# A change to a kernel

A Trainium2 kernel in raw Bass. Each change is traced through the code before it is run; then its result is given, and at the end why.

## The inputs

The reference program's inputs, by name, type and shape:

~~~text
x: float32 [8, 256, 256]
ctx_2048: float32 [8, 1601, 256]
mask_BxS2_bk0: bool [8, 1601]
L0_xattn_wq: float32 [256, 2048]
L0_xattn_wk: float32 [256, 512]
L0_xattn_wv: float32 [256, 512]
L0_xattn_wo: float32 [2048, 256]
L0_xattn_wk_ctx: float32 [256, 512]
L0_xattn_wv_ctx: float32 [256, 512]
L0_xattn_q_norm_w: float32 [128]
L0_xattn_k_norm_w: float32 [128]
L0_ffn_gate: float32 [8, 256]
L0_ffn_expert_bias: float32 [8]
L0_ffn_w1: float32 [8, 128, 256]
L0_ffn_w2: float32 [8, 256, 128]
L0_ffn_w3: float32 [8, 128, 256]
L0_ffn_shared_w1: float32 [128, 256]
L0_ffn_shared_w2: float32 [256, 128]
L0_ffn_shared_w3: float32 [128, 256]
L1_ffn_router_w: float32 [256, 8]
L1_ffn_gate_w: float32 [8, 256, 512]
L1_ffn_up_w: float32 [8, 256, 512]
L1_ffn_down_w: float32 [8, 512, 256]
~~~

## The kernel

This version passes the check below. Parts that the changes do not touch are left out, as marked.

~~~python
from collections import namedtuple
from contextlib import ExitStack
import concourse.bass as bass
from concourse import mybir
F32 = mybir.dt.float32
F32R = mybir.dt.float32r
BF16 = mybir.dt.bfloat16
U32 = mybir.dt.uint32
U8 = mybir.dt.uint8
ALU = mybir.AluOpType
ACT = mybir.ActivationFunctionType
AX = mybir.AxisListType
P = 128
B, L, D = 8, 256, 256
T = 1601
NH, NKV, HD = 16, 4, 128
GRP = NH // NKV
DC = D // P
# ... lines 19 to 21 left out
CT = -(-T // P)
# ... lines 23 to 39 left out
    def sem(name):
        sems.append(ctx.enter_context(nc.semaphore(name)))
        return sems[-1]
# ... lines 43 to 86 left out
    sb, _, sem = scope(ctx, nc)
# ... lines 88 to 91 left out
def self_projections(nc, x_sb, x_dram, const_loads, consts_loaded, w_dram, rope_dram, qw_dram, kw_dram, q_dram, k_dram, v_dram,
# ... lines 93 to 95 left out
    with ExitStack() as ctx:
        sb, psum, sem = scope(ctx, nc)
# ... lines 98 to 106 left out
        xn = sb("xn1", [P, 2, D])
        xt_hi = sb("xt1_hi", [P, 2, DC, P], F32R)
        xt_lo = sb("xt1_lo", [P, 2, DC, P], F32R)
# ... lines 110 to 150 left out
        with nc.Block() as block:
# ... lines 152 to 192 left out
            def _(act):
# ... lines 194 to 205 left out
                def high(t):
                    act.wait_ge(xt_ready, t + 1)
                    if t >= 2:
                        act.wait_ge(proj_done, (t - 1) * GRAN)
                        act.wait_ge(v_done, t - 1)
                    nc.scalar.activation(xt_hi[:, t % 2, :, :], ps_x[:, 0:D].rearrange("p (c n) -> p c n", c=DC),
                                         ACT.Copy).then_inc(xt_hi_done, 1)
# ... lines 213 to 260 left out
            def _(dve):
# ... lines 262 to 281 left out
                def low_w(j):
                    cols = slice(j * 512, j * 512 + 512)
                    dve.wait_ge(w_hi_done, j + 1)
                    nc.vector.tensor_tensor(w_lo[:, :, cols], w_raw[:, :, cols], w_hi[:, :, cols].bitcast(F32),
                                            ALU.subtract).then_inc(w_lo_done[j], 1)
# ... lines 287 to 343 left out
            def _(pool):
# ... lines 345 to 350 left out
                def low_w(j):
                    cols = slice(j * 512, j * 512 + 512)
                    pool.wait_ge(w_hi_done, j + 1)
                    nc.gpsimd.tensor_tensor(w_lo[:, :, cols], w_raw[:, :, cols], w_hi[:, :, cols].bitcast(F32),
                                            ALU.subtract).then_inc(w_lo_done[j], 1)
# ... lines 356 to 367 left out
                def low_context(n):
                    if n < C_PIECES:
                        cols = slice(n * 256, n * 256 + 256)
                        pool.wait_ge(w2_hi_done, n + 1)
                        nc.gpsimd.tensor_tensor(w2_lo[:, :, cols], w2_raw[:, :, cols], w2_hi[:, :, cols].bitcast(F32),
                                                ALU.subtract).then_inc(w2_lo_done, 1)
                    else:
                        p = n - C_PIECES
                        pool.wait_ge(c_hi_done, p + 1)
                        nc.gpsimd.tensor_tensor(c_lo[:, p, :, :, :], c_raw[:, p, :, :].rearrange("p t (c n) -> p t c n", c=DC),
                                                c_hi[:, p, :, :, :].bitcast(F32), ALU.subtract).then_inc(c_lo_done, 1)
# ... lines 379 to 452 left out
def context_projections(nc, ctx_dram, kw_dram, wo_dram, q_dram, k_dram, v_dram, r_dram, half, ident, casts, consts_loaded, ones_bf, q_sums, ctx_operands, operands):
# ... lines 454 to 461 left out
    WO_PIECES = 2 * TB
# ... lines 463 to 468 left out
    with ExitStack() as ctx:
        sb, psum, sem = scope(ctx, nc)
# ... lines 471 to 503 left out
        with nc.Block() as block:
            @block.sync
            def _(sp):
                sp.dma_start(kw_col[:, :], kw_dram.rearrange("(p a) -> p a", a=1)).then_inc(kw_loaded, 16)
                sp.dma_start(wo_raw[:, :, :], wo_dram.rearrange("(h p) n -> p h n", p=P)).then_inc(wo_loaded, 16)
                for j in range(TB):
                    sp.sem_inc(k_written[j], 16)
                    sp.sem_inc(v_written[j], 16)
                def body(i):
                    for t in range(TB):
# ... lines 514 to 516 left out
                        sp.sem_inc(store_begun, 1)
# ... lines 518 to 520 left out
                        sp.sem_inc(store_begun, 1)
# ... lines 522 to 544 left out
            def _(act):
                def load(i, p):
                    act.sem_inc(load_begun, 1)
                    act.dma_start(c_raw[:, p % 2, :, :], ctx_dram[bass.ds((i * 2 + p) * 2, 2)].rearrange("t p c n -> p t (c n)")).then_inc(c_loaded[p % 2], 16)
                def high(i, p):
                    j, before = pair_place(i, p)
                    act.wait_ge(c_loaded[j], 16 * (before + 1))
                    if positive((i * 2 + p - 1) * 2):
                        act.wait_ge(v_done, (i * 2 + p - 1) * 2)
                    nc.scalar.activation(c_hi[:, j, :, :, :], c_raw[:, j, :, :].rearrange("p t (c n) -> p t c n", c=DC), ACT.Copy).then_inc(c_hi_done, 1)
# ... lines 555 to 612 left out
            def _(dve):
                def low(i, p):
# ... lines 615 to 618 left out
                    nc.vector.tensor_tensor(c_lo[:, j, :, :, :], c_raw[:, j, :, :].rearrange("p t (c n) -> p t c n", c=DC),
                                            c_hi[:, j, :, :, :].bitcast(F32), ALU.subtract).then_inc(c_lo_done, 1)
# ... lines 621 to 636 left out
                def low_wo(x):
                    heads = slice(x * WO_HEADS, (x + 1) * WO_HEADS)
                    dve.wait_ge(wo_hi_done, x + 1)
                    nc.vector.tensor_tensor(wo_lo[:, heads, :], wo_raw[:, heads, :], wo_hi[:, heads, :].bitcast(F32),
                                            ALU.subtract).then_inc(wo_lo_done, 1)
                def low_operand(n):
                    if n < WO_PIECES:
                        low_wo(n)
                    elif n < WO_PIECES + KQ_PIECES:
                        raw, hi, lo = kq_piece(operands, q0, k0, n - WO_PIECES)
                        dve.wait_ge(kq_hi, n - WO_PIECES + 1)
                        nc.vector.tensor_tensor(lo, raw, hi.bitcast(F32), ALU.subtract).then_inc(kq_lo, 1)
                    else:
                        raw, hi, lo = v_piece(operands, v0, n - WO_PIECES - KQ_PIECES)
                        dve.wait_ge(vv_hi, n - WO_PIECES - KQ_PIECES + 1)
                        nc.vector.tensor_tensor(lo, raw, hi.bitcast(F32), ALU.subtract).then_inc(vv_lo, 1)
# ... lines 653 to 678 left out
            def _(pool):
                def root(i, t):
                    pool.wait_ge(sum_done, i * TB + t + 1)
                    pool.sem_inc(sum_taken, 1)
# ... lines 683 to 753 left out
BODY_IT = 2
BODY_U = BODY_IT * UNITS
SLOTS = 8
PC = 512
PB = 4
RING = 4
KQ_PIECES, V_PIECES = 6, 4
# ... lines 761 to 768 left out
    sb, _, sem = scope(ctx, nc)
    first = [sb(f"{name}_{part}0", shape, F32R) for name, shape in OPERANDS for part in ("hi", "lo")]
# ... lines 771 to 797 left out
def attention(nc, q_dram, k_dram, v_dram, r_dram, x_sb, ident, ident_bf, mask_bf, ctx_operands, operands):
    _, _, _, kq_loaded, v_loaded, wo_hi, wo_lo, first, (kq_hi, kq_lo, vv_hi, vv_lo), _, q_scaled = operands
    with ExitStack() as ctx:
        sb, psum, sem = scope(ctx, nc)
        second = [sb(f"{name}_{part}1", shape, F32R) for name, shape in OPERANDS for part in ("hi", "lo")]
# ... lines 803 to 812 left out
        ps_s = psum("ps_s", [P, 4, PC])
# ... lines 814 to 834 left out
        with nc.Block() as block:
# ... lines 836 to 849 left out
            def _(act):
                def exp(i, n, p):
                    _, qt, _ = head(i, n)
                    lo, hi = score_cols(qt, p)
                    hi = min(hi, NKV_USED)
                    if p == 0:
                        act.wait_ge(neg_max_ready, i * 16 + n + 1)
                    if p == 0:
                        act.wait_ge(sum_ready, i * 16 + n - 1 + 2)
                    else:
                        act.wait_ge(t_ready, T_CREDIT + i * 64 + 8 * (n // 2 - 2) + 2 * p + 2)
                    source = ps_s[:, p, lo - p * PC:hi - p * PC] if p else prob[n % PB][:, lo:hi]
                    nc.scalar.activation(prob[n % PB][:, lo:hi], source, ACT.Exp,
                                         bias=neg_max[:, n % PB:n % PB + 1],
                                         accum_out=piece_sum[:, n % 2, p:p + 1]).then_inc(exp_done, 1)
                def high(i, u, c):
                    k = 8 * u + c
                    qt = (u // 2) % QT
                    bs = [x % 2 for x in blocks_of(qt, c)]
                    cols = slice(bs[0] * 256, bs[-1] * 256 + 256)
                    keys = slice(0, keys_of(blocks_of(qt, c)[-1]))
                    act.wait_ge(t_ready, T_CREDIT + i * 64 + k + 1)
                    act.wait_ge(pv_done, PV_CREDIT + i * 64 + k + 1 - RING)
                    nc.scalar.activation(pt_hi[keys, k % RING, cols], ps_t[keys, k % 2, cols], ACT.Copy).then_inc(hi_done, 1)
# ... lines 874 to 895 left out
                act.sem_inc(o_hi_done, O_CREDIT)
# ... lines 897 to 929 left out
            def _(dve):
                def piece_maximum(i, n, p):
                    _, qt, _ = head(i, n)
                    lo, hi = score_cols(qt, p)
# ... lines 934 to 956 left out
                def low(i, u, c):
# ... lines 958 to 961 left out
                    keys = slice(0, keys_of(blocks_of(qt, c)[-1]))
                    dve.wait_ge(hi_done, i * 64 + k + 1)
                    dve.wait_ge(pv_done, PV_CREDIT + i * 64 + k + 1 - RING)
                    nc.vector.tensor_tensor(pt_lo[keys, k % RING, cols], ps_t[keys, k % 2, cols],
                                            pt_hi[keys, k % RING, cols].bitcast(F32), ALU.subtract).then_inc(lo_done, 1)
                def low_o(i, u):
# ... lines 968 to 971 left out
                    nc.vector.tensor_tensor(o_lo[:, (u // 2) % 2, 2 * pp:2 * pp + 2, :],
                                            ps_o[:, u % 2, 0:2 * P].rearrange("p (h q) -> p h q", h=2),
                                            o_hi[:, (u // 2) % 2, 2 * pp:2 * pp + 2, :].bitcast(F32), ALU.subtract).then_inc(o_lo_done, 1)
# ... lines 975 to 981 left out
                dve.sem_inc(sum_ready, 2)
                dve.sem_inc(o_lo_done, O_CREDIT)
                dve.sem_inc(y_added, YA_CREDIT)
# ... lines 985 to 1021 left out
            def _(pool):
                def normalise(i, n):
                    _, qt, _ = head(i, n)
                    pool.wait_ge(inv_ready, i * 16 + n + 1)
                    pool.sem_inc(norm_begun, 1)
                    for p in range(4):
                        lo, hi = score_cols(qt, p)
# ... lines 1029 to 1031 left out
                def split_kq(i, it, x):
                    raw, hi, lo = kq_piece(operands, (q_hi[it % BODY_IT], q_lo[it % BODY_IT]), (k_hi[it % BODY_IT], k_lo[it % BODY_IT]), x)
# ... lines 1034 to 1036 left out
                    nc.gpsimd.tensor_tensor(lo, raw, hi.bitcast(F32), ALU.subtract).then_inc(kq_lo, 1)
                def split_v(i, it, x):
                    raw, hi, lo = v_piece(operands, (v_hi[it % BODY_IT], v_lo[it % BODY_IT]), x)
# ... lines 1040 to 1042 left out
                    nc.gpsimd.tensor_tensor(lo, raw, hi.bitcast(F32), ALU.subtract).then_inc(vv_lo, 1)
                pool.sem_inc(norm_done, N_CREDIT)
# ... lines 1045 to 1067 left out
            def _(pe):
                def scores(i, n, p):
                    gi, qt, h = head(i, n)
                    lo, hi = score_cols(qt, p)
# ... lines 1072 to 1080 left out
                    nc.tensor.matmul(out, q_lo[gi][:, h, qs], k_hi[gi][:, lo:hi], start=False, stop=True).then_inc(scores_ready, 1)
                def transposes(i, u, c):
# ... lines 1083 to 1088 left out
                    for blk in blocks_of(qt, c):
                        keys = keys_of(blk)
# ... lines 1091 to 1095 left out
                def products(i, u, c):
# ... lines 1097 to 1107 left out
                    for blk in blocks_of(qt, c):
                        vs = slice(blk * HD, blk * HD + HD)
                        cols = slice((blk % 2) * 256, (blk % 2) * 256 + 256)
                        keys = slice(0, keys_of(blk))
# ... lines 1112 to 1128 left out
                pe.sem_inc(t_ready, T_CREDIT)
                pe.sem_inc(pv_done, PV_CREDIT)
                pe.sem_inc(y_ready, YR_CREDIT)
# ... lines 1132 to 1136 left out
                def body(i, last):
                    for u in range(BODY_U):
                        for s in range(SLOTS):
# ... lines 1140 to 1153 left out
                            elif s == 2 and u == 0 and positive(i):
# ... lines 1155 to 1160 left out
EXP_FLOOR = -44.0
SHARED = NG
STEPS0 = NG * E0
XB_RING, XBT_RING = 4, 4
# ... lines 1165 to 1171 stand in the diff
    return MemoryOperands(
# ... lines 1173 to 1179 stand in the diff
def raw_rows(m):
    return m.area[:, CT * D:2 * CT * D].rearrange("p (t n) -> p t n", t=CT)
def piece_cols(p):
    return MEM_PIECES[p][0] * P, min(MEM_PIECES[p][1] * P, T)
def keys_of_piece(w, b, x):
    return w[b % 2][:, :, MEM_PIECES[x][0] * P:MEM_PIECES[x][1] * P].rearrange("p c (t n) -> p t c n", n=P)
def raw_of_piece(m, x):
    return raw_keys(m)[:, MEM_PIECES[x][0]:MEM_PIECES[x][1], :].rearrange("p t (c n) -> p t c n", c=DC)
def load_mask(sp, mask_dram, m, b, j):
    sp.dma_start(m.mask[:, j, :], mask_dram[bass.ds(b, 1), :].to_broadcast([P, T])).then_inc(m.m_loaded[j], 16)
def load_keys(sp, ctx_t_dram, m, b, x):
    lo, hi = MEM_PIECES[x]
    sp.dma_start(raw_keys(m)[:, lo:hi, :], ctx_t_dram[bass.ds(b * CT + lo, hi - lo)].rearrange("t p c n -> p t (c n)")).then_inc(m.t_loaded[x], 16)
def load_rows(sp, ctx_dram, m, b, x):
    lo, hi = MEM_PIECES[x]
    sp.dma_start(raw_rows(m)[:, lo:hi, :], ctx_dram[bass.ds(b, 1), lo * P:hi * P, :].rearrange("a (t p) d -> p (a t) d", p=P)).then_inc(m.r_loaded[x], 16)
def scale_rstd(nc, dve, rstd, rstd_ready, m, first, end):
    dve.wait_ge(rstd_ready, end)
    tiles = slice(first * NORM_TILES, end * NORM_TILES)
    nc.vector.tensor_scalar(m.rstd_scaled[:, tiles], rstd[:, tiles], float(D) ** -0.5, None, ALU.mult).then_inc(m.scaled, 1)
def make_penalty(nc, m, b):
    nc.vector.tensor_scalar(m.pen[:, b % 2, :], m.mask[:, b % 2, :], -NEG, NEG, ALU.mult, ALU.add).then_inc(m.pen_ready, 1)
def score_piece(nc, m, t_hi, t_lo, n, b, p):
    lo, hi = piece_cols(p)
    hi += (hi - lo) % 2
    out = m.ps_s[:, p, 0:hi - lo]
    for c in range(DC):
        a_hi, a_lo = m.xt_hi[:, n % 2, c, :], m.xt_lo[:, n % 2, c, :]
        k_hi, k_lo = t_hi[b % 2][:, c, lo:hi], t_lo[b % 2][:, c, lo:hi]
        nc.tensor.matmul(out, a_hi, k_hi, start=c == 0, stop=False)
# ... lines 1210 to 1216 stand in the diff
        sb, psum, sem = scope(ctx, nc)
        N = GT * P
        norm = norm_memory(sb, sem, "norm2")
        w_raw = memory.area[:, 0:3 * E0 * D].rearrange("p (n e d) -> p n e d", n=3, e=E0)
# ... lines 1221 to 1224 left out
        xn = sb("xn4", [P, NT, D])
# ... lines 1226 to 1281 left out
        with nc.Block() as block:
            @block.sync
            def _(sp):
# ... lines 1285 to 1288 left out
                sp.dma_start(sw[:, 2, :], sw2_dram).then_inc(sw_loaded, 16)
                for e in range(E0):
                    for n, w in enumerate((w1_dram, w3_dram)):
# ... lines 1292 to 1297 stand in the diff
                        sp.wait_ge(h3_ready, k - XBT_RING + 1)
                    sp.sem_inc(turn_begun, 1)
# ... lines 1300 to 1318 stand in the diff
            @block.gpsimd
            def _(pool):
                for part in range(NORM_PARTS):
# ... lines 1322 to 1326 left out
                def scale(k):
# ... lines 1328 to 1330 left out
                    pool.sem_inc(scale_begun, 1)
                    for t in range(GT):
                        tile = i * GT + t
                        nc.gpsimd.tensor_scalar(xb[:, k % XB_RING, t * D:(t + 1) * D], xn[:, tile, :], weight[:, tile, e:e + 1], 1.0,
                                                ALU.mult, ALU.mult).then_inc(xb_ready, 1)
                pool.wait_ge(xn_ready, NT)
                for k in range(STEPS0):
# ... lines 1338 to 1353 stand in the diff
                    act.wait_ge(logits, i + 1)
                    nc.scalar.activation(score_exp[:, i * GT:(i + 1) * GT, :], ps_logits[i].rearrange("p (t e) -> p t e", t=GT), ACT.Exp,
                                         scale=-1.0).then_inc(score_exps, 1)
# ... lines 1357 to 1402 left out
                for k in range(STEPS0):
# ... lines 1404 to 1410 left out
                    if k == STEPS0 - 2:
                        act.wait_ge(memory.xt_ready, 2)
                        for v in range(2):
                            nc.scalar.activation(memory.xt_hi[:, v, :, :], first_x[v], ACT.Copy).then_inc(memory.xt_hi_done, 1)
# ... lines 1415 to 1417 left out
            def _(dve):
# ... lines 1419 to 1483 left out
                for part in range(NORM_PARTS):
# ... lines 1485 to 1487 left out
                    for t in range(part * NORM_TILES, (part + 1) * NORM_TILES):
                        nc.vector.tensor_scalar(xn[:, t, :], x_sb[:, t, :], mean_var[:, t, 0:1], rstd[:, t:t + 1],
                                                ALU.subtract, ALU.mult).then_inc(xn_ready, 1)
# ... lines 1491 to 1496 stand in the diff
                copy_h1(1)
                shared_gated(0)
                copy_h1(2)
                denominator(0)
                for k in range(STEPS0):
# ... lines 1502 to 1508 left out
                        shared_gated(k // E0 + 1)
                    if k % E0 == 3 and k > E0:
                        dve.wait_ge(x_added, 2 * (k // E0))
# ... lines 1512 to 1517 stand in the diff
                        dve.wait_ge(memory.scaled, 1)
                        for v in range(2):
                            nc.vector.tensor_scalar(memory.xn[:, v, :], x_sb[:, v, :], mean_var[:, v, 0:1], memory.rstd_scaled[:, v:v + 1],
                                                    ALU.subtract, ALU.mult).then_inc(memory.xn_ready, 1)
                    if k == STEPS0 - 1:
                        dve.wait_ge(memory.xt_hi_done, 2)
                        for v in range(2):
                            nc.vector.tensor_tensor(memory.xt_lo[:, v, :, :], first_x[v], memory.xt_hi[:, v, :, :].bitcast(F32),
                                                    ALU.subtract).then_inc(memory.xt_lo_done, 1)
# ... lines 1527 to 1534 stand in the diff
            def _(pe):
                def turn(g):
                    pe.wait_ge(xn_ready, 2 * g + 2)
                    if g >= 4:
                        pe.wait_ge(xt_copied, g - 3)
                    for t in range(2):
                        for c in range(DC):
                            at = (t * DC + c) * P
                            last = nc.tensor.transpose(turned[g % 4][:, at:at + P], xn[:, 2 * g + t, c * P:c * P + P], ident[:, :])
# ... lines 1544 to 1630 left out
                for k in range(STEPS0):
# ... lines 1632 to 1643 left out
                    if k == STEPS0 - 3:
                        pe.wait_ge(memory.xn_ready, 2)
                        pe.wait_ge(h1_copied, STEPS0 - 1)
                        for v in range(2):
                            for c in range(DC):
                                last = nc.tensor.transpose(first_x[v][:, c, :], memory.xn[:, v, c * P:c * P + P], ident[:, :])
# ... lines 1650 to 1656 stand in the diff
                first_scores(0)
                sums(STEPS0 - 1)
                pe.wait_ge(h1_copied, STEPS0)
                pe.wait_ge(h3_copied, STEPS0)
                for p in range(1, AHEAD):
                    first_scores(p)
def memory_attention(nc, memory, x_sb, norm, ctx_t_dram, ctx_dram, mask_dram, x_rows, rows_written, mean_var, rstd, half, ident):
# ... lines 1664 to 1666 left out
    SL = len(MEM_PIECES)
    RINGC = 4
    with ExitStack() as ctx:
        sb, psum, sem = scope(ctx, nc)
        raw_r, pen, rstd_scaled, xn, xt_hi, xt_lo, ps_s = raw_rows(memory), memory.pen, memory.rstd_scaled, memory.xn, memory.xt_hi, memory.xt_lo, memory.ps_s
        keys_odd = sb("keys5_odd", [P, 2, DC, MEM_KEYS], F32R)
        t_hi, t_lo = [memory.keys[:, 0], keys_odd[:, 0]], [memory.keys[:, 1], keys_odd[:, 1]]
        r_hi = sb("r_hi5", [P, 2, CT, D], F32R)
        r_lo = sb("r_lo5", [P, 2, CT, D], F32R)
# ... lines 1676 to 1681 left out
        row_sum = sb("row_sum5", [P, 2])
        inv_row = sb("inv_row5", [P, 2])
        inv_sum = sb("inv_sum5", [P, 2])
# ... lines 1685 to 1694 stand in the diff
        pt_ready, hi_done, lo_done, pv_done, x_added = sem("pt5"), sem("pt5_his"), sem("pt5_los"), sem("pv5"), sem("x5_added")
# ... lines 1696 to 1707 stand in the diff
                def both(i, more):
# ... lines 1709 to 1725 stand in the diff
            @block.gpsimd
# ... lines 1727 to 1733 stand in the diff
                                            keys_of_piece(t_hi, b, x).bitcast(F32), ALU.subtract).then_inc(tl_done, 1)
                def split_r(i, b, x):
                    lo, hi = MEM_PIECES[x]
                    pool.wait_ge(rh_done, (i * 2 + b) * 4 + x + 1)
                    if positive((i * 2 + b - 1) * 2 * SL):
                        pool.wait_ge(pv_done, (i * 2 + b - 1) * 2 * SL)
                    nc.gpsimd.tensor_tensor(r_lo[:, b % 2, lo:hi, :], raw_r[:, lo:hi, :], r_hi[:, b % 2, lo:hi, :].bitcast(F32),
                                            ALU.subtract).then_inc(rl_done, 1)
                def normalise(i, v):
                    tile = i * UB + v
                    pool.wait_ge(xt_ready, tile - 1)
# ... lines 1745 to 1750 stand in the diff
                        pool.wait_ge(scaled, 2)
                    for u in range(UB):
                        if exists(u + 4, last):
                            normalise(i, u + 4)
                        if i == 0 and u == 2:
                            norm_rstd(nc, pool, mean_var, rstd, half, norm, EARLY)
                        for x in (2 * (u % 2), 2 * (u % 2) + 1):
                            if not last:
                                split_t(i, u // 2 + 2, x)
                            if not (last and u >= 2):
                                split_r(i, u // 2 + 1, x)
# ... lines 1762 to 1766 left out
            def _(act):
                def split_t(i, b, x):
                    lo, hi = MEM_PIECES[x]
                    act.wait_ge(t_loaded[x], (i * 2 + b + 1) * 16)
                    if positive((i * 2 + b - 1) * 2 * SL):
                        act.wait_ge(scores_ready, (i * 2 + b - 1) * 2 * SL)
                    nc.scalar.activation(keys_of_piece(t_hi, b, x), raw_of_piece(memory, x), ACT.Copy).then_inc(th_done, 1)
                def split_r(i, b, x):
                    lo, hi = MEM_PIECES[x]
                    act.wait_ge(r_loaded[x], (i * 2 + b + 1) * 16)
                    if positive((i * 2 + b - 1) * 2 * SL):
                        act.wait_ge(pv_done, (i * 2 + b - 1) * 2 * SL)
                    nc.scalar.activation(r_hi[:, b % 2, lo:hi, :], raw_r[:, lo:hi, :], ACT.Copy).then_inc(rh_done, 1)
                def exp(i, n, p):
                    lo, hi = piece_cols(p)
                    if p == 0:
                        act.wait_ge(neg_max_ready, i * UB + n + 1)
                        if positive(i * UB + n - 1):
                            act.wait_ge(sum_ready, i * UB + n - 1)
                    nc.scalar.activation(prob[:, n % 2, lo:hi], prob[:, n % 2, lo:hi], ACT.Exp, bias=neg_max[:, n % 4:n % 4 + 1],
                                         accum_out=piece_sum[:, n % 2, p:p + 1]).then_inc(exp_done, 1)
                def high(i, u, c):
                    k = u * SL + c
                    w = len(blocks(c)) * P
                    act.wait_ge(pt_ready, i * UB * SL + k + 1)
                    if positive(i * UB * SL + k + 1 - RINGC):
                        act.wait_ge(pv_done, i * UB * SL + k + 1 - RINGC)
                    nc.scalar.activation(pt_hi[:, k % RINGC, 0:w], ps_t[:, k % 2, 0:w], ACT.Copy).then_inc(hi_done, 1)
                def high_x(i, v):
# ... lines 1796 to 1798 left out
                    nc.scalar.activation(xt_hi[:, v % 2, :, :], ps_o[:, v % 2, D:2 * D].rearrange("p (c n) -> p c n", c=DC), ACT.Copy).then_inc(xt_hi_done, 1)
                def store_rows(i, u):
                    at = i * UB + u
                    act.wait_ge(x_added, at + 1)
# ... lines 1803 to 1821 stand in the diff
                        for s in range(SL):
                            if exists(u + (s + 1) // SL, last):
                                high(i, u + (s + 1) // SL, (s + 1) % SL)
                            if exists(u + 1, last):
                                exp(i, u + 1, s)
                            x = 2 * (u % 2) + s // 2
                            if s % 2 == 0 and not last:
                                split_t(i, u // 2 + 2, x)
                            if s % 2 == 1 and not (last and u >= 2):
                                split_r(i, u // 2 + 1, x)
# ... lines 1832 to 1835 left out
                            elif s == 3 and positive(i):
# ... lines 1837 to 1844 left out
            def _(dve):
                def normalise(i, v):
# ... lines 1847 to 1849 left out
                    nc.vector.tensor_scalar(xn[:, v % 2, :], x_sb[:, tile, :].rearrange("p a n -> p (a n)"),
                                            mean_var[:, tile, 0], rstd_scaled[:, tile], ALU.subtract, ALU.mult).then_inc(xn_ready, 1)
                def low_x(i, v):
                    dve.wait_ge(xt_hi_done, i * UB + v + 1)
                    if positive((i * UB + v - 1) * SL):
                        dve.wait_ge(scores_ready, (i * UB + v - 1) * SL)
                    nc.vector.tensor_tensor(xt_lo[:, v % 2, :, :], ps_o[:, v % 2, D:2 * D].rearrange("p (c n) -> p c n", c=DC),
                                            xt_hi[:, v % 2, :, :].bitcast(F32), ALU.subtract).then_inc(xt_lo_done, 1)
                def penalty(i, b):
                    dve.wait_ge(m_loaded[b % 2], 16 * (i + b // 2 + 1))
                    if positive((i * 2 + b - 1) * 2 * SL):
                        dve.wait_ge(max_ready, (i * 2 + b - 1) * 2 * SL)
                    make_penalty(nc, memory, b)
                def piece_maximum(i, n, p):
                    lo, hi = piece_cols(p)
                    if p == 0 and n % 2 == 0:
                        dve.wait_ge(pen_ready, i * 2 + n // 2 + 1)
# ... lines 1867 to 1869 left out
                    nc.vector.tensor_tensor_reduce(prob[:, n % 2, lo:hi], ps_s[:, p, 0:hi - lo], pen[:, (n // 2) % 2, lo:hi], 1.0, 4.0 * NEG,
# ... lines 1871 to 1884 left out
                def low(i, u, c):
# ... lines 1886 to 1890 left out
                    nc.vector.tensor_tensor(pt_lo[:, k % RINGC, 0:w], ps_t[:, k % 2, 0:w], pt_hi[:, k % RINGC, 0:w].bitcast(F32),
                                            ALU.subtract).then_inc(lo_done, 1)
                def add_x(i, u):
                    tile = bass.ds(i * UB + u, 1)
                    dve.wait_ge(inv_ready, i * UB + u + 1)
                    dve.wait_ge(pv_done, (i * UB + u + 1) * SL)
# ... lines 1897 to 1926 stand in the diff
                                piece_maximum(i, u + 2, s)
                            if s == 0:
                                inverse_sum(i, u)
                            if s == 1:
                                if positive(i * UB + u):
                                    add_x(i, u - 1) if u else add_x(i - 1, UB - 1)
                                if u % 2 == 0 and not last:
                                    penalty(i, u // 2 + 2)
                            if s == 2 and exists(u + 3, last):
                                low_x(i, u + 3)
# ... lines 1937 to 1950 left out
            def _(pe):
                def transpose_x(i, v):
                    if i * UB + v < 4:
                        pe.wait_ge(xn_ready, v + 1)
                    else:
                        pe.wait_ge(xn_pool, i * UB + v - 3)
# ... lines 1957 to 1960 left out
                    for c in range(DC):
                        last = nc.tensor.transpose(ps_o[:, v % 2, D + c * P:D + c * P + P], xn[:, v % 2, c * P:c * P + P], ident[:, :])
                    last.then_inc(xt_ready, 1)
                def scores(i, n, p):
# ... lines 1965 to 1971 left out
                    score_piece(nc, memory, t_hi, t_lo, n, b, p)
# ... lines 1973 to 1980 left out
                def products(i, u, c):
                    k = u * SL + c
                    b = (u // 2) % 2
                    if c == 0:
                        if not (isinstance(i, int) and i * UB + u + 3 > NT):
                            pe.wait_ge(xt_lo_done, i * UB + u + 3)
# ... lines 1987 to 1993 stand in the diff
                        p_hi, p_lo = pt_hi[:, k % RINGC, n * P:n * P + P], pt_lo[:, k % RINGC, n * P:n * P + P]
                        nc.tensor.matmul(out, p_hi, r_hi[:, b, blk, :], start=blk == 0, stop=False)
                        nc.tensor.matmul(out, p_hi, r_lo[:, b, blk, :], start=False, stop=False)
                        last = nc.tensor.matmul(out, p_lo, r_hi[:, b, blk, :], start=False, stop=blk == CT - 1)
# ... lines 1998 to 2021 left out
def route_to_slots(nc, x_sb, router_dram, weights_dram, weights, w_loaded, mean_var, rstd, half, ident, upper_bf, ones_bf, iota,
                   read_at, write_at, fact, expert_of):
    with ExitStack() as ctx:
        sb, psum, sem = scope(ctx, nc)
        norm = norm_memory(sb, sem, "norm4")
        router = sb("router6", [P, DC, E1])
        xn = sb("xn6", [P, NT, D])
# ... lines 2029 to 2074 left out
        with nc.Block() as block:
# ... lines 2076 to 2081 left out
            def _(dve):
# ... lines 2083 to 2086 left out
                for t in range(NT):
# ... lines 2088 to 2092 left out
                    nc.vector.tensor_scalar(xn[:, t, :], x_sb[:, t, :], mean_var[:, t, 0:1], rstd[:, t:t + 1], ALU.subtract, ALU.mult).then_inc(xn_ready, 1)
# ... lines 2094 to 2097 left out
                dve.sem_inc(choice_begun, 1)
# ... lines 2099 to 2101 left out
                dve.sem_inc(choice_begun, 1)
# ... lines 2103 to 2117 left out
                nc.vector.tensor_scalar(slots[:, :], share_int[:, :], TO_INT, None, ALU.subtract).then_inc(slots_ready, 1)
# ... lines 2119 to 2124 left out
                nc.vector.tensor_tensor(first_slot[:, :], end[:, :], slots[:, :], ALU.subtract).then_inc(first_slots, 1)
# ... lines 2126 to 2135 left out
                nc.vector.tensor_scalar(slot_part[:, :], place[:, :], 1.0 / P, (P - 1) / (2 * P), ALU.mult, ALU.subtract).then_inc(slot_parts, 1)
# ... lines 2137 to 2139 left out
                nc.vector.tensor_scalar(slot[:, :], slot_int[:, :], TO_INT, None, ALU.subtract).then_inc(slot_ready, 1)
# ... lines 2141 to 2164 left out
                nc.vector.tensor_scalar(read_at[:, :], fact[:, 0, :], 1.0, 0.0, ALU.subtract, ALU.max).then_inc(at_ready, 1)
# ... lines 2166 to 2169 left out
                nc.vector.tensor_scalar(write_at[:, :], holds[:, :], 1.0, None, ALU.subtract).then_inc(at_ready, 1)
# ... lines 2171 to 2219 left out
def moe_slots(nc, x_rows, rows_written, weights, out_rows, ident, read_at, write_at, fact, expert_of, w_loaded):
# ... lines 2221 to 2223 left out
    with ExitStack() as ctx:
        sb, psum, sem = scope(ctx, nc)
        xg = sb("xg7", [P, RING, D])
        xn = sb("xn7", [P, 2, D])
# ... lines 2228 to 2243 left out
        with nc.Block() as block:
# ... lines 2245 to 2332 left out
            def _(dve):
                def normalise(s):
# ... lines 2335 to 2337 left out
                    nc.vector.tensor_scalar(xn[:, s % 2, :], xg[:, s % RING, :], fact[:, 1, s:s + 1], fact[:, 2, s:s + 1],
                                            ALU.subtract, ALU.mult).then_inc(xn_ready, 1)
# ... lines 2340 to 2373 left out
        sb, _, sem = scope(ctx, nc)
# ... lines 2375 to 2451 left out
~~~

## The check

Each version is built for the chip and then run in the instruction-level simulator with its race detector on. The run must end, and the outputs must be finite and agree with the reference within bounds. A version can fail by a data race, a semaphore race, a deadlock, NaN or inf, wrong values, a read of memory that it has not written, or a refusal by the build. The simulator fills memory that was never written with NaN and refuses most reads of bytes that still belong to an earlier tile. The race detector takes semaphore waits and drains, with what follows from them, as order. Queue order serves between TensorE's matmuls and transposes, except in the row-tile case below; on another engine it does not order a compute instruction's write after an earlier compute instruction's read, whatever the distance. It also counts as data races, when nothing orders them, two engines on one PSUM bank and 32-partition quadrant, reads included; two matmuls from different row tiles of one tiling mode into one bank and quadrant; and two Pool instructions in which different Q7 cores both read or both write the same 16 partitions, the cores being counted from each operand's start partition. A wait on an engine's compute instruction covers its earlier compute instructions. Most reads of SBUF or PSUM bytes last written under another tensor's name are refused, padding included.

## Change 1, to the kernel above

~~~diff
--- before.py
+++ after.py
@@ -1165,7 +1165,7 @@
 MEM_KEYS = CT * P
 MEM_PIECES = [(0, 3), (3, 6), (6, 9), (9, CT)]
 MemoryOperands = namedtuple("MemoryOperands", [
-    "area", "keys", "mask", "pen", "rstd_scaled", "xn", "xt_hi", "xt_lo", "ps_s", "t_loaded", "r_loaded", "m_loaded", "th_done", "tl_first",
+    "area", "keys", "mask", "pen", "rstd_scaled", "xn", "xt_hi", "xt_lo", "ps_s", "t_loaded", "r_loaded", "m_loaded", "th_first", "tl_first",
     "pen_ready", "scaled", "xn_ready", "xt_ready", "xt_hi_done", "xt_lo_done", "scores_ready"])
 def memory_operands(ctx, nc):
     sb, psum, sem = scope(ctx, nc)
@@ -1173,7 +1173,7 @@
         area=sb("area5", [P, 2 * CT * D]), keys=sb("keys5_even", [P, 2, DC, MEM_KEYS], F32R), mask=sb("mask5", [P, 2, T], U8), pen=sb("pen5", [P, 2, T], BF16),
         rstd_scaled=sb("rstd5", [P, NT]), xn=sb("xn5", [P, 2, D]), xt_hi=sb("xt5_hi", [P, 2, DC, P], F32R), xt_lo=sb("xt5_lo", [P, 2, DC, P], F32R),
         ps_s=psum("ps_s5", [P, len(MEM_PIECES), 512]), t_loaded=[sem(f"t5_loaded{x}") for x in range(4)], r_loaded=[sem(f"r5_loaded{x}") for x in range(4)],
-        m_loaded=[sem(f"m5_loaded{j}") for j in range(2)], th_done=sem("t5_hi"), tl_first=sem("t5_lo_first"), pen_ready=sem("pen5s"), scaled=sem("rstd5s"),
+        m_loaded=[sem(f"m5_loaded{j}") for j in range(2)], th_first=sem("t5_hi_first"), tl_first=sem("t5_lo_first"), pen_ready=sem("pen5s"), scaled=sem("rstd5s"),
         xn_ready=sem("xn5s"), xt_ready=sem("xt5s"), xt_hi_done=sem("xt5_his"), xt_lo_done=sem("xt5_los"), scores_ready=sem("scores5"))
 def raw_keys(m):
     return m.area[:, 0:CT * D].rearrange("p (t n) -> p t n", t=CT)
@@ -1210,7 +1210,14 @@
         nc.tensor.matmul(out, a_hi, k_lo, start=False, stop=False)
         last = nc.tensor.matmul(out, a_lo, k_hi, start=False, stop=c == DC - 1)
     last.then_inc(m.scores_ready, 1)
+def piece_of(t):
+    return [x for x in range(len(MEM_PIECES)) if MEM_PIECES[x][0] <= t < MEM_PIECES[x][1]][0]
+def block_of(w, t):
+    return w[:, :, t * P:t * P + P]
+def raw_block(m, t):
+    return raw_keys(m)[:, t, :].rearrange("p (c n) -> p c n", c=DC)
 AHEAD = 3
+FIRST_SPLIT = 6
 def moe_two_of_eight(nc, memory, ctx_t_dram, ctx_dram, mask_dram, x_sb, norm_next, gate_dram, bias_dram, w1_dram, w3_dram, w2_dram, sw1_dram, sw3_dram, sw2_dram,
                      mean_var, rstd, half, ident, ident_bf, iota):
     with ExitStack() as ctx:
@@ -1292,6 +1299,8 @@
                         sp.dma_start(w_raw[:, n, e, :].rearrange("p (c h) -> p c h", c=DC),
                                      w[e].rearrange("(c p) h -> p c h", p=P)).then_inc(w_loaded[e], 16)
                     sp.dma_start(w_raw[:, 2, e, :], w2_dram[e]).then_inc(w_loaded[e], 16)
+                    if e in (2, 4):
+                        load_mask(sp, mask_dram, memory, e // 2 - 1, e // 2 - 1)
                 def turn(k):
                     sp.wait_ge(xb_ready, (k + 1) * GT)
                     if k >= XBT_RING:
@@ -1300,19 +1309,19 @@
                     sp.dma_start(xbt[:, k % XBT_RING, :, :], xb[:, k % XB_RING, :], transpose=True).then_inc(xbt_loaded[k % XBT_RING], 16)
                 for k in range(STEPS0):
                     turn(k)
-                    if k == 8:
+                    if k == 2:
                         sp.wait_ge(w_cast, 3 * E0)
-                    if k >= 8 and k % 2 == 0:
-                        x = k // 2 - 4
-                        if x < 4:
-                            load_keys(sp, ctx_t_dram, memory, 0, x)
-                        elif x < 6:
-                            load_mask(sp, mask_dram, memory, x - 4, x - 4)
-                        elif x < 10:
-                            load_rows(sp, ctx_dram, memory, 0, x - 6)
+                    if 2 <= k < 6:
+                        load_keys(sp, ctx_t_dram, memory, 0, k - 2)
+                    elif k >= 8 and k % 2 == 0 and k < 16:
+                        load_rows(sp, ctx_dram, memory, 0, k // 2 - 4)
+                    elif k in (16, 18):
+                        j = k // 2 - 8
+                        sp.wait_ge(memory.pen_ready, j + 1)
+                        load_mask(sp, mask_dram, memory, j + 2, j)
                 for x in range(4):
-                    sp.wait_ge(memory.th_done, x + 1)
-                    sp.wait_ge(memory.tl_first, x + 1)
+                    sp.wait_ge(memory.th_first, MEM_PIECES[x][1])
+                    sp.wait_ge(memory.tl_first, MEM_PIECES[x][1])
                     load_keys(sp, ctx_t_dram, memory, 1, x)
                 for j in range(XBT_RING):
                     sp.wait_ge(xbt_loaded[j], 16 * (STEPS0 // XBT_RING))
@@ -1338,16 +1347,13 @@
                     if k % E0 == 0:
                         pool.wait_ge(weighted, k // E0 + 1)
                     scale(k)
+                    if FIRST_SPLIT <= k + 1 and (k + 1 - FIRST_SPLIT) % 2 == 0 and (k + 1 - FIRST_SPLIT) // 2 < CT:
+                        t = (k + 1 - FIRST_SPLIT) // 2
+                        pool.wait_ge(memory.t_loaded[piece_of(t)], 16)
+                        nc.gpsimd.tensor_copy(block_of(memory.keys[:, 0], t), raw_block(memory, t)).then_inc(memory.th_first, 1)
                     if k % E0 == 0 and k > E0:
                         norm_rstd(nc, pool, mean_var, rstd, half, norm_next, k // E0 - 2)
                 norm_rstd(nc, pool, mean_var, rstd, half, norm_next, NG - 2)
-                keys_hi, keys_lo = [memory.keys[:, 0]], [memory.keys[:, 1]]
-                for x in range(4):
-                    pool.wait_ge(memory.t_loaded[x], 16)
-                    nc.gpsimd.tensor_copy(keys_of_piece(keys_hi, 0, x), raw_of_piece(memory, x)).then_inc(memory.th_done, 1)
-                    pool.wait_ge(memory.th_done, x + 1)
-                    nc.gpsimd.tensor_tensor(keys_of_piece(keys_lo, 0, x), raw_of_piece(memory, x),
-                                            keys_of_piece(keys_hi, 0, x).bitcast(F32), ALU.subtract).then_inc(memory.tl_first, 1)
             @block.scalar
             def _(act):
                 def exponential_scores(i):
@@ -1491,6 +1497,9 @@
                 dve.wait_ge(gate_loaded, 32)
                 for i in range(NG):
                     choose(i)
+                    if 1 <= i <= 2:
+                        dve.wait_ge(memory.m_loaded[i - 1], 16)
+                        make_penalty(nc, memory, i - 1)
                 for j in range(SHARED):
                     shared_silu(j)
                 copy_h1(0)
@@ -1512,6 +1521,11 @@
                         norm_mean_var(nc, dve, x_sb, mean_var, norm_next, k // E0 - 1)
                     if k >= 2:
                         copy_y(k - 2)
+                    if k >= FIRST_SPLIT and (k - FIRST_SPLIT) % 2 == 0 and (k - FIRST_SPLIT) // 2 < CT:
+                        t = (k - FIRST_SPLIT) // 2
+                        dve.wait_ge(memory.th_first, t + 1)
+                        nc.vector.tensor_tensor(block_of(memory.keys[:, 1], t), raw_block(memory, t), block_of(memory.keys[:, 0], t).bitcast(F32),
+                                                ALU.subtract).then_inc(memory.tl_first, 1)
                     if k == STEPS0 - 5:
                         scale_rstd(nc, dve, rstd, norm_next[-1], memory, 0, 2)
                     if k == STEPS0 - 4:
@@ -1527,8 +1541,6 @@
                     silu(k)
                     gated(k)
                 copy_y(STEPS0 - 2)
-                dve.wait_ge(memory.m_loaded[0], 16)
-                make_penalty(nc, memory, 0)
                 copy_y(STEPS0 - 1)
                 add_x(NG - 1)
             @block.tensor
@@ -1650,7 +1662,7 @@
                             last.then_inc(memory.xt_ready, 1)
                 def first_scores(p):
                     pe.wait_ge(memory.xt_lo_done, 2)
-                    pe.wait_ge(memory.tl_first, p + 1)
+                    pe.wait_ge(memory.tl_first, MEM_PIECES[p][1])
                     score_piece(nc, memory, [memory.keys[:, 0]], [memory.keys[:, 1]], 0, 0, p)
                 outputs(STEPS0 - 1)
                 sums(STEPS0 - 2)
@@ -1685,10 +1697,10 @@
         ps_t = psum("ps_t5", [P, 2, 512])
         ps_o = psum("ps_o5", [P, 2, 512])
         EARLY = NORM_PARTS - 1
-        t_loaded, r_loaded, m_loaded, th_done, tl_first = memory.t_loaded, memory.r_loaded, memory.m_loaded, memory.th_done, memory.tl_first
+        t_loaded, r_loaded, m_loaded, th_first, tl_first = memory.t_loaded, memory.r_loaded, memory.m_loaded, memory.th_first, memory.tl_first
         pen_ready, scaled, xn_ready, xt_ready, xt_hi_done, xt_lo_done = memory.pen_ready, memory.scaled, memory.xn_ready, memory.xt_ready, memory.xt_hi_done, memory.xt_lo_done
         scores_ready = memory.scores_ready
-        tl_done, rh_done, rl_done, xn_pool = sem("t5_lo"), sem("r5_hi"), sem("r5_lo"), sem("xn5_pool")
+        th_done, tl_done, rh_done, rl_first, rl_done, xn_pool = sem("t5_hi"), sem("t5_lo"), sem("r5_hi"), sem("r5_lo_first"), sem("r5_lo"), sem("xn5_pool")
         mask_begun, store_begun, zeroed = sem("mask5_begun"), sem("store5_begun"), sem("zeroed5")
         max_ready, neg_max_ready, exp_done = sem("max5"), sem("neg_max5s"), sem("exp5")
         sum_ready, recip_ready, inv_ready = sem("sum5"), sem("recip5"), sem("inv5")
@@ -1696,12 +1708,19 @@
         def exists(n, last):
             return not (last and n >= UB)
         def wait_low(engine, b, x):
-            if b < 2:
-                engine.wait_ge(tl_first, b * 4 + x + 1)
+            if b == 0:
+                engine.wait_ge(tl_first, MEM_PIECES[x][1])
+            elif b == 1:
+                engine.wait_ge(tl_first, CT + x + 1)
             else:
                 engine.wait_ge(tl_done, (b - 2) * 4 + x + 1)
         def blocks(c):
             return range(*MEM_PIECES[c])
+        def wait_low_rows(engine, b, x):
+            if b == 0 and x < 2:
+                engine.wait_ge(rl_first, x + 1)
+            else:
+                engine.wait_ge(rl_done, b * 4 + x - 1)
         with nc.Block() as block:
             @block.sync
             def _(sp):
@@ -1709,17 +1728,21 @@
                     for j in range(2):
                         for x in range(4):
                             if more:
-                                sp.wait_ge(th_done, (i * 2 + j + 1) * 4 + x + 1)
+                                if i == 0 and j == 0:
+                                    sp.wait_ge(th_first, CT + x + 1)
+                                else:
+                                    sp.wait_ge(th_done, (i * 2 + j - 1) * 4 + x + 1)
                                 wait_low(sp, i * 2 + j + 1, x)
                                 load_keys(sp, ctx_t_dram, memory, i * 2 + j + 2, x)
                             if more or j == 0:
                                 sp.wait_ge(rh_done, (i * 2 + j) * 4 + x + 1)
-                                sp.wait_ge(rl_done, (i * 2 + j) * 4 + x + 1)
+                                wait_low_rows(sp, i * 2 + j, x)
                                 load_rows(sp, ctx_dram, memory, i * 2 + j + 1, x)
                         if more:
-                            sp.wait_ge(pen_ready, i * 2 + j + 1)
-                            sp.sem_inc(mask_begun, 1)
-                            load_mask(sp, mask_dram, memory, i * 2 + j + 2, j)
+                            if i * 2 + j + 4 < B:
+                                sp.wait_ge(pen_ready, i * 2 + j + 3)
+                                sp.sem_inc(mask_begun, 1)
+                                load_mask(sp, mask_dram, memory, i * 2 + j + 4, j)
                 for i in range(LAST):
                     both(i, True)
                 both(LAST, False)
@@ -1727,7 +1750,7 @@
             def _(pool):
                 nc.gpsimd.memset(prob[:, :, T:MEM_KEYS], 0.0).then_inc(zeroed, 1)
                 def split_t(i, b, x):
-                    pool.wait_ge(th_done, (i * 2 + b) * 4 + x + 1)
+                    pool.wait_ge(th_done, (i * 2 + b - 2) * 4 + x + 1)
                     if positive((i * 2 + b - 2) * 2 * SL + 2 * SL):
                         pool.wait_ge(scores_ready, (i * 2 + b - 1) * 2 * SL)
                     nc.gpsimd.tensor_tensor(keys_of_piece(t_lo, b, x), raw_of_piece(memory, x),
@@ -1745,6 +1768,9 @@
                     nc.gpsimd.tensor_scalar(xn[:, v % 2, :], x_sb[:, tile, :], mean_var[:, tile, 0:1], rstd_scaled[:, tile:tile + 1],
                                             ALU.subtract, ALU.mult).then_inc(xn_pool, 1)
                 for x in range(4):
+                    pool.wait_ge(t_loaded[x], 2 * 16)
+                    nc.gpsimd.tensor_copy(keys_of_piece(t_hi, 1, x), raw_of_piece(memory, x)).then_inc(th_first, 1)
+                for x in range(2, 4):
                     split_r(0, 0, x)
                 def body(i, last):
                     if i == 1:
@@ -1803,19 +1829,14 @@
                     act.sem_inc(store_begun, 1)
                     act.dma_start(x_rows[bass.ds(at * P, P), :], x_sb[:, bass.ds(at, 1), :].rearrange("p a n -> p (a n)")).then_inc(rows_written, 16)
                 split_r(0, 0, 0)
-                split_t(0, 1, 0)
-                split_t(0, 1, 1)
                 split_r(0, 0, 1)
+                split_r(0, 0, 2)
                 act.wait_ge(zeroed, 1)
-                exp(0, 0, 0)
-                exp(0, 0, 1)
-                split_t(0, 1, 2)
-                high(0, 0, 0)
-                exp(0, 0, 2)
+                for p in range(SL):
+                    exp(0, 0, p)
+                    if p == 1:
+                        high(0, 0, 0)
                 high_x(0, 2)
-                split_r(0, 0, 2)
-                exp(0, 0, 3)
-                split_t(0, 1, 3)
                 split_r(0, 0, 3)
                 def body(i, last):
                     for u in range(UB):
@@ -1897,30 +1918,34 @@
                     x_t = x_sb[:, tile, :].rearrange("p a n -> p (a n)")
                     nc.vector.scalar_tensor_tensor(x_t, ps_o[:, u % 2, 0:D], inv_sum[:, u % 2:u % 2 + 1], x_t, ALU.mult, ALU.add).then_inc(x_added, 1)
                 def low_t(b, x):
-                    dve.wait_ge(th_done, b * 4 + x + 1)
+                    dve.wait_ge(th_first, CT + x + 1)
                     nc.vector.tensor_tensor(keys_of_piece(t_lo, b, x), raw_of_piece(memory, x),
                                             keys_of_piece(t_hi, b, x).bitcast(F32), ALU.subtract).then_inc(tl_first, 1)
+                def low_r(x):
+                    lo, hi = MEM_PIECES[x]
+                    dve.wait_ge(rh_done, x + 1)
+                    nc.vector.tensor_tensor(r_lo[:, 0, lo:hi, :], raw_r[:, lo:hi, :], r_hi[:, 0, lo:hi, :].bitcast(F32), ALU.subtract).then_inc(rl_first, 1)
                 for p in range(SL):
                     piece_maximum(0, 0, p)
                 negative_maximum(0, 0)
                 normalise(0, 2)
+                low_r(0)
                 low_t(1, 0)
                 piece_maximum(0, 1, 0)
                 piece_maximum(0, 1, 1)
-                low_t(1, 1)
                 low(0, 0, 0)
                 piece_maximum(0, 1, 2)
-                low_x(0, 2)
                 piece_maximum(0, 1, 3)
                 negative_maximum(0, 1)
+                low_x(0, 2)
                 low(0, 0, 1)
-                low_t(1, 2)
-                penalty(0, 1)
+                low_r(1)
                 normalise(0, 3)
-                low_t(1, 3)
                 def body(i, last):
                     for u in range(UB):
                         for s in range(SL):
+                            if i == 0 and u == 0 and s > 0:
+                                low_t(1, s)
                             if s < SL - 1 and exists(u + (s + 2) // SL, last):
                                 low(i, u + (s + 2) // SL, (s + 2) % SL)
                             if exists(u + 2, last):
@@ -1987,7 +2012,7 @@
                         if positive(i * UB + u - 1):
                             pe.wait_ge(x_added, i * UB + u - 1)
                     if u % 2 == 0:
-                        pe.wait_ge(rl_done, (i * 2 + u // 2) * 4 + c + 1)
+                        wait_low_rows(pe, i * 2 + u // 2, c)
                     pe.wait_ge(lo_done, i * UB * SL + k + 1)
                     out = ps_o[:, u % 2, 0:D]
                     for n, blk in enumerate(blocks(c)):
~~~

### Trace

1. Diff in order.
 - `th_done` in the shared operands becomes `th_first`; helpers `piece_of`, `block_of`, `raw_block` and `FIRST_SPLIT = 6` are added.
 - MoE sync: masks 0 and 1 load among the weights; keys load at k = 2..5 and rows at k = 8, 10, 12, 14; masks 2 and 3 load at k = 16, 18; the tail waits count blocks.
 - MoE Pool: 13 block copies into `memory.keys[:, 0]` inside the loop; the split block after it goes.
 - MoE Vector: penalties 0 and 1 in the `choose` loop; 13 subtractions into `memory.keys[:, 1]`; the end penalty goes.
 - MoE PE: `first_scores` waits in blocks.
 - Memory attention: new `th_done`, `rl_first`; changed `wait_low`, new `wait_low_rows`; the mask load runs two batches further ahead; Pool makes batch 1's high keys and `split_r` pieces 2, 3; Act drops four `split_t`; Vector takes `low_r(0)`, `low_r(1)`, moves `low_t(1, 1..3)` into body u = 0 and drops `penalty(0, 1)`.

2. Sizes. T = 1601 gives CT = 13 and pieces ending at 3, 6, 9, 13. Area holds 6656 columns and w_raw 3·E0·256 of them; E0 = 8 (6144) fits. With 16 tiles and GT = 4, NG = 4 and STEPS0 = 32. Blocks t = 0..12 fall at Vector k = 6, 8, ..., 30 and Pool k = 5, 7, ..., 29, so all 13 run.

3. Overwriting the weights. Keys occupy columns 0..3327 of the area, under w_raw. Can the load at k = 2 hit an unread weight? `if k == 2: sp.wait_ge(w_cast, 3 * E0)` precedes every key and row load, with the same count 24 as before. Does that earlier wait hang? Turns 0, 1 and 2 are already issued; a hang needs a cast that is issued only behind a later turn. The cast lines are left out, so this stays an open risk.

4. Block split. Block t: Pool waits `t_loaded[piece_of(t)]` ≥ 16, copies and raises `th_first` to t+1. Vector waits t+1, subtracts and raises `tl_first` to t+1. First trip: Pool k = 5 needs key piece 0, loaded after turn 2. Middle trip t = 6: Pool k = 17, piece 2, loaded at k = 4. Last: t = 12, Pool k = 29, Vector k = 30. Can Pool and Vector lock? scale(k−1) needs turns about four steps older, and those need `h3_ready` older still. Pool's `norm_rstd` at k = 16 and 24 needs statistics that Vector makes in earlier groups. Vector's `scale_rstd` at k = 27 needs two parts, given at Pool k = 16 and 24. No printed cycle appears.

5. Shapes: `block_of` is [P, DC, P], `raw_block` [P, c, n] with 2·128 = 256. Block 12 ends at 1664 = MEM_KEYS. All operands are in SBUF and start at partition 0, so Pool cores keep to their own partitions and GpSimd touches no PSUM.

6. Raw keys reuse. The tail waits `th_first` and `tl_first` at 3, 6, 9, 13 before loading batch 1, so both readers of each piece are done. `first_scores(p)` waits `tl_first` at the same ends; Vector waited on `th_first`, so the high halves follow too.

7. Masks. Slot 0: loads give `m_loaded[0]` 16 for batch 0; Vector waits 16 at i = 1 and raises `pen_ready` to 1; the load of batch 2 waits for that 1. Slot 1 likewise with 2. In attention, `penalty(0, 2)` waits 16·2 = 32, which batch 2 supplies, and max_ready 8, which covers pen slot 0's readers. Sync then waits `pen_ready` 3 before batch 4. At i = 2 the test 2·2+0+4 < 8 fails, so batch 7 is last; penalty for batch 6 waits 64 = four loads. The counts close, and each increment follows the earlier wait.

8. `th_done` restarts from zero at batch 2: Act raises it there; Pool waits (2i+b−2)·4+x+1, which is 1 at i = 0, b = 2, x = 0. Sync at i = 0, j = 1 waits (0+1−1)·4+x+1 = x+1 for batch 2. Batch 1 uses `th_first` 14..17 and `tl_first` 14..17, each with one producing engine (Pool, Vector). Names and counts agree.

9. Rows. Pool now raises `rl_done` only for pieces 2, 3 of batch 0, so the count is b·4+x−1: piece 2 gives 1, batch 1 piece 0 gives 3. Vector raises `rl_first` to 1 and 2. Act produces `rh_done` in order 0, 1, 2, 3, so `low_r(x)` waiting x+1 reads the right piece. Batch 2's Pool write to `r_lo` slot 0 waits `pv_done` 8, whose products waited on `rl_first`. No unordered write is left.

10. Odd keys. Pool copies after `t_loaded` 32; Vector's `low_t(1, x)` waits CT+x+1. Later Act and Pool writes for batch 3 wait `scores_ready` 16, after PE read both halves. The first reads find bytes written under `keys5_odd`.

11. Does the late `low_t(1, s)` hang? Sync at x = 1 waits `tl_first` 15, supplied at Vector u = 0, s = 1. Act's `split_t(0, 2, 1)` at s = 2 waits for that load, but `high(0, 0, 2)` at s = 1 and `high(0, 0, 3)`, first in s = 2, come before it. Vector's s = 0 `low(0, 0, 2)` needs only the former. `pen_ready` 3 comes at Vector s = 1, and sync reaches it after piece 3 (s = 3). These queues advance.

12. PE is the remaining party: scores(0, 2, 1) waits `tl_first` 15, which Vector issues after `low(0, 0, 2)`. If PE places those scores before transposes(0, 0, 2), a cycle follows. That PE schedule is left out. The printed steady code has a similar demand: `low_x(u+3)` at s = 2 follows `low(u+1, 0)`, so scores(u+3, 0) must already follow those transposes; the new demand is one piece tighter. Nothing printed shows the cycle.

13. Moved `low_x(0, 2)`: it waits `xt_hi_done` 3, given by Act after its four exps of tile 0, and scores_ready 4. Tile 1's maxima before it need only tile 1's scores. Act's `split_r(0, 0, 3)` follows, and Pool's piece 3 needs that alone. It closes.

14. Weighing: the memory accesses and counts close. The riskiest new access is the key load over w_raw from k = 2, closed by `sp.wait_ge(w_cast, 3 * E0)`. What remains is a possible hang in the unprinted PE or cast order. The forecast is a pass, with deadlock as the likeliest failure.

Verdict before the run: it passes the check (chance of passing: 70 in 100).

### Result

The version passed the check. It also gave the right result on a Trainium2 chip.

## Why change 1 passed

A near version failed with a semaphore race:

~~~text
SemaphoreRace: Activation (I-46559) increments semaphore 226:t5_hi from 17 to 18 and is not ordered after SP (I-46175)'s wait for it >= 15, which can be met by Pool (I-46342) (incremented it to 15) and also by this update: on hardware the wait may pass after either.
~~~

From that version to this one (the hunks that bear on the fault; 6 others are left out):

~~~diff
--- before.py
+++ after.py
@@ -1699,8 +1698,8 @@
         ps_o = psum("ps_o5", [P, 2, 512])
         EARLY = NORM_PARTS - 1
-        t_loaded, r_loaded, m_loaded, th_done, tl_first = memory.t_loaded, memory.r_loaded, memory.m_loaded, memory.th_done, memory.tl_first
+        t_loaded, r_loaded, m_loaded, th_first, tl_first = memory.t_loaded, memory.r_loaded, memory.m_loaded, memory.th_first, memory.tl_first
         pen_ready, scaled, xn_ready, xt_ready, xt_hi_done, xt_lo_done = memory.pen_ready, memory.scaled, memory.xn_ready, memory.xt_ready, memory.xt_hi_done, memory.xt_lo_done
         scores_ready = memory.scores_ready
-        tl_done, rh_done, rl_first, rl_done, xn_pool = sem("t5_lo"), sem("r5_hi"), sem("r5_lo_first"), sem("r5_lo"), sem("xn5_pool")
+        th_done, tl_done, rh_done, rl_first, rl_done, xn_pool = sem("t5_hi"), sem("t5_lo"), sem("r5_hi"), sem("r5_lo_first"), sem("r5_lo"), sem("xn5_pool")
         mask_begun, store_begun, zeroed = sem("mask5_begun"), sem("store5_begun"), sem("zeroed5")
         max_ready, neg_max_ready, exp_done = sem("max5"), sem("neg_max5s"), sem("exp5")
@@ -1730,5 +1729,8 @@
                         for x in range(4):
                             if more:
-                                sp.wait_ge(th_done, FIRST_KEYS + (i * 2 + j + 1) * 4 + x + 1)
+                                if i == 0 and j == 0:
+                                    sp.wait_ge(th_first, CT + x + 1)
+                                else:
+                                    sp.wait_ge(th_done, (i * 2 + j - 1) * 4 + x + 1)
                                 wait_low(sp, i * 2 + j + 1, x)
                                 load_keys(sp, ctx_t_dram, memory, i * 2 + j + 2, x)
@@ -1749,5 +1751,5 @@
                 nc.gpsimd.memset(prob[:, :, T:MEM_KEYS], 0.0).then_inc(zeroed, 1)
                 def split_t(i, b, x):
-                    pool.wait_ge(th_done, FIRST_KEYS + (i * 2 + b) * 4 + x + 1)
+                    pool.wait_ge(th_done, (i * 2 + b - 2) * 4 + x + 1)
                     if positive((i * 2 + b - 2) * 2 * SL + 2 * SL):
                         pool.wait_ge(scores_ready, (i * 2 + b - 1) * 2 * SL)
@@ -1768,5 +1770,5 @@
                 for x in range(4):
                     pool.wait_ge(t_loaded[x], 2 * 16)
-                    nc.gpsimd.tensor_copy(keys_of_piece(t_hi, 1, x), raw_of_piece(memory, x)).then_inc(th_done, 1)
+                    nc.gpsimd.tensor_copy(keys_of_piece(t_hi, 1, x), raw_of_piece(memory, x)).then_inc(th_first, 1)
                 for x in range(2, 4):
                     split_r(0, 0, x)
@@ -1917,5 +1919,5 @@
                     nc.vector.scalar_tensor_tensor(x_t, ps_o[:, u % 2, 0:D], inv_sum[:, u % 2:u % 2 + 1], x_t, ALU.mult, ALU.add).then_inc(x_added, 1)
                 def low_t(b, x):
-                    dve.wait_ge(th_done, FIRST_KEYS + b * 4 + x + 1)
+                    dve.wait_ge(th_first, CT + x + 1)
                     nc.vector.tensor_tensor(keys_of_piece(t_lo, b, x), raw_of_piece(memory, x),
                                             keys_of_piece(t_hi, b, x).bitcast(F32), ALU.subtract).then_inc(tl_first, 1)
~~~

The change moves batch 1's high halves from Activation to Pool, while Activation still makes batch 2's. The weak place is the semaphore that counts them.

In the near version both engines raised `t5_hi`. The definition of `FIRST_KEYS` is not printed; 13 − 4 = 9 fits the message's counts, and with it SP waited for 9 + 4 + x + 1: 14, 15, 16, 17. Pool's copies take the count to those values. The load of batch 2's piece 0, issued after the first of these waits, lets Activation run its piece-0 split and raise the same semaphore, and nothing printed puts that after SP's wait for 15 or after the increments which that wait counted. The message names this: Activation's update from 17 to 18 is not ordered after SP's wait for 15, which Pool met and this update could also meet. That the Activation instruction is batch 2's piece 0 is likely, from the count 18.

The passing lines split the counts. Pool's `tensor_copy` of `keys_of_piece(t_hi, 1, x)` raises `th_first`, read by `sp.wait_ge(th_first, CT + x + 1)` and by Vector's `low_t`. Activation's `split_t` raises a separate `th_done`, counted from zero at batch 2. Each semaphore has one producing engine. The rule is that an increment which a wait did not count, but which could also meet it, must be ordered after that wait or after the increments which the wait counted.

The trace in hindsight. Step 8 decided it: "each with one producing engine" for `th_first` 14..17 and `tl_first` 14..17, with Activation alone raising `th_done` from batch 2. It closed this as a matter of counts and did not say that a shared semaphore would let Activation's update meet SP's wait; step 14 ranked the key load over `w_raw` as riskiest instead.

Step 3 (the cast order), step 4 (how far `scale` trails the turns) and step 12 (the PE schedule) rested on left-out lines; steps 2 to 4 also inferred E0 = 8 and NG = 4. The run ended with right values in the simulator and on the chip, so the hangs feared in steps 3 and 12 did not occur.

To carry over. When part of a job moves to another engine, check each semaphore that both engines would raise: for every wait on it, the other engine's increments which the wait does not count, but which could also meet it, must be ordered after the wait or after the increments which it counts, or each engine needs its own count.
